# A change to a kernel

A Trainium2 kernel in raw Bass. Each change is traced through the code before it is run; then its result is given, and at the end why.

## The inputs

The reference program's inputs, by name, type and shape:

~~~text
r_item_emb_d128: float32 [2048, 128]
r_item_id: int32 [2048]
r_likes_level: int32 [2048]
r_views_level: int32 [2048]
r_item_seq: int32 [2048, 50]
L0_rec_item_table: float32 [91718, 128]
L0_rec_cate_table: float32 [11, 128]
L0_rec_mm_w: float32 [128, 128]
L0_rec_mm_b: float32 [128]
L0_rec_mm_ln_g: float32 [128]
L0_rec_mm_ln_b: float32 [128]
L0_rec_aw1: float32 [512, 64]
L0_rec_ab1: float32 [64]
L0_rec_aw2: float32 [64, 1]
L0_rec_ab2: float32 [1]
L0_rec_se_w1: float32 [5, 2]
L0_rec_se_b1: float32 [2]
L0_rec_se_w2: float32 [2, 5]
L0_rec_se_b2: float32 [5]
L0_rec_bil_W: float32 [4, 128, 128]
L0_rec_cross_K: float32 [2, 1920, 1920]
L0_rec_cross_bias: float32 [2, 1920]
L0_rec_w1: float32 [1920, 512]
L0_rec_b1: float32 [512]
L0_rec_ln1g: float32 [512]
L0_rec_ln1b: float32 [512]
L0_rec_w2: float32 [512, 256]
L0_rec_b2: float32 [256]
L0_rec_ln2g: float32 [256]
L0_rec_ln2b: float32 [256]
L0_rec_w3: float32 [256, 1]
L0_rec_b3: float32 [1]
~~~

## The kernel

This version passes the check below. Parts that the changes do not touch are left out, as marked.

~~~python
from contextlib import ExitStack
import concourse.bass as bass
from concourse import mybir
ALU = mybir.AluOpType
ACT = mybir.ActivationFunctionType
AX = mybir.AxisListType
F32 = mybir.dt.float32
F32R = mybir.dt.float32r
I32 = mybir.dt.int32
P = 128
EMB = 128
SEQ = 50
# ... lines 13 to 19 stand in the diff
NB = TPC * P
GRP = 10
SUB = 5
NG = SEQ // GRP
KG = 5
# ... lines 25 to 31 stand in the diff
H1 = 512
H2 = 256
RING = 4
WRING = 6
LOOK = RING - 1
FINAL = 9
SBUFS = 3
BANKS = 2
# ... lines 40 to 45 left out
DMA = 16
ROWS = {}
_at = 0
for _name, _n in (("mm_b", EMB), ("mm_g", EMB), ("mm_lb", EMB), ("ab1", HID), ("aw2", HID), ("b1", H1),
                  ("b2", H2), ("se_w1", 2 * FIELDS), ("se_b1", 2), ("se_w2", 2 * FIELDS), ("se_b2", FIELDS),
# ... lines 51 to 57 left out
for _name, _n in (("g1", 4), ("lb1", 4), ("g2", 2), ("lb2", 2), ("w3", 2 * TPC * TPC), ("cb", 2 * FEATS), ("ab1t", 1), ("aw2h", 2)):
    COLS[_name] = (_at, _at + _n)
    _at += _n
NCOLS = _at
# ... lines 62 to 76 stand in the diff
        self.fc = TILES[chunk - 1] if chunk else 0
# ... lines 78 to 108 stand in the diff
    ins.then_inc(sem, 1)
    eng.wait_ge(sem, 1).then_inc(sem, -1)
def build(nc, idx_d, table_d, cate_d, embT_d, rows_d, cols_d, mmw_d, aw1_d, bil_d, kx_d, w1_d, w2_d, out_d, ntiles):
    assert sum(TILES) == ntiles
    with ExitStack() as ctx:
        def sb(name, shape, dt=F32):
            return ctx.enter_context(nc.sbuf_tensor(name, shape, dt))
        def ps(name, shape):
            return ctx.enter_context(nc.psum_tensor(name, shape, F32))
        def sem(name):
            return ctx.enter_context(nc.semaphore(name))
# ... lines 120 to 122 left out
        xps = flat[:, 0:4 * 512].rearrange("p (k n) -> p k n", n=512)
        mps = xps[:, FCB, :]
        turns = flat[:, TURN * 512:(TURN + 3) * 512]
        tps10 = turns[:, 0:GRP * P]
        tps = turns[:, 0:SUB * P]
# ... lines 128 to 133 left out
        tps2 = spare[:, 0:SUB * P]
        gps2 = spare[:, SUB * P:(SUB + 1) * P]
        x_at = -(-nc.sbuf_base // 32) * 32
        x1f = sb("x1f", [P, TPC, FEATS, P])
        x0f = sb("x0f", [P, TPC, FEATS, P])
# ... lines 139 to 146 stand in the diff
        Wl = nc.alloc_sbuf_tensor_at("Wl", [P, WRING, KG * P], F32R, offset=raw_at)
        Wh = sb("Wh", [P, RING, KG * P], F32R)
        e = sb("e", [P, NG * GRP, EMB])
# ... lines 150 to 153 left out
        S = sb("S", [P, SBUFS, FIELDS, EMB])
# ... lines 155 to 160 left out
        nmax = sb("nmax", [P, NG + 1])
        corr = sb("corr", [P, NG + 1])
# ... lines 163 to 165 left out
        cb = tiny[:, 0:2]
# ... lines 167 to 185 left out
        dn = sb("dn", [P, TPC * H1 // P, P])
# ... lines 187 to 213 left out
        def col(name, k, n=1):
            a, _ = COLS[name]
            return cols[:, a + k:a + k + n]
# ... lines 217 to 222 left out
        idx_in = sem("idx_in")
# ... lines 224 to 229 left out
        img_stored = sem("img_stored")
        img_landed = [sem(f"img_landed{i}") for i in range(SBUFS)]
# ... lines 232 to 237 stand in the diff
        split_free = sem("split_free")
        hi_done = sem("hi_done")
# ... lines 240 to 243 left out
        x_ready = sem("x_ready")
        x0_free = sem("x0_free")
        bank_free = sem("bank_free")
        mm_done = sem("mm_done")
        xnew_ready = sem("xnew_ready")
# ... lines 249 to 251 left out
        e_landed = [sem(f"e_landed{i}") for i in range(NG)]
# ... lines 253 to 266 left out
        sum_done = sem("sum_done")
        scaled = sem("scaled")
# ... lines 269 to 288 left out
        logits_ready = sem("logits_ready")
        lexp_ready = sem("lexp_ready")
# ... lines 291 to 302 stand in the diff
        raw_final = e[:].rearrange("p s d -> p (s d)")
        hi_final = X1h[:].rearrange("p t f b -> p (t f b)")
        lo_final = X1l[:].rearrange("p t f b -> p (t f b)")
        def w1_order(c):
            return [b for b in W1_ORDER if b < TILES[c]]
        def raw_slot(w):
            return w % WRING
# ... lines 310 to 313 left out
        def by_tile(x, c):
            return x.rearrange("p (t b) -> p t b", b=P)[:, 0:TILES[c], :]
        def fresh(c, layer, n):
            return (x1f, x0f)[layer][:, 0:TILES[c], n, :]
        def e_sub(t, g, u, s):
            return e[:, groups(t)[g][0] + 2 * s + u, :]
        def landed(t, g):
            if (t, g) == (LAST, NG):
                return e_last, 2 * TAPER[NG][1] * DMA
            less = 2 * TAPER[NG][1] if g == NG - 1 and t >= LAST else 0
            return e_landed[g], ((t + 1) * GRP - less) * DMA
        block = ctx.enter_context(nc.Block())
        @block.sync
        def _(sp):
            sp.dma_start(idx_all[:, 0, :], idx_d[:, 0, :]).then_inc(idx_first, DMA)
            sp.dma_start(idx_all[:, 1:ntiles, :], idx_d[:, 1:ntiles, :]).then_inc(idx_in, DMA)
            sp.dma_start(dn[:].rearrange("p f b -> p (f b)"), embT_d).then_inc(img_in, DMA)
            sp.dma_start(mmw, mmw_d).then_inc(img_in, DMA)
            sp.dma_start(img_rows.rearrange("p q n -> p (q n)"), rows_d[:, 0:IMG_ROWS]).then_inc(img_in, DMA)
            sp.dma_start(rows[:], rows_d[:, IMG_ROWS:NROWS]).then_inc(consts_in, DMA)
            sp.dma_start(cols[:], cols_d).then_inc(consts_in, DMA)
            sp.dma_start(aw1, aw1_d.rearrange("(q p) n -> p q n", p=P)).then_inc(consts_in, DMA)
# ... lines 336 to 343 stand in the diff
                    for f in range(ENDING, TOTAL):
                        sp.dma_start(final_slot(raw_final, f), source(f)).then_inc(final_landed, DMA)
                if w >= WRING:
                    sp.wait_ge(w_free, 1).then_inc(w_free, -1)
                src = source(w)
                sp.dma_start(raw[:, raw_slot(w), 0:width(w)], src).then_inc(raw_landed[raw_slot(w)], DMA)
            sp.wait_ge(out_stored, CHUNKS * DMA)
        @block.gpsimd
        def _(pool):
# ... lines 353 to 367 left out
                gather(S[:, b, 1, :], cate_d, t, SEQ + 2, feat_landed[b])
            features(0)
# ... lines 370 to 377 stand in the diff
                        if freed:
                            pool.wait_ge(e_free, freed).then_inc(e_free, -freed)
# ... lines 380 to 382 left out
                        if t >= AHEAD and (s + 1) % SUB == 0:
                            pool.wait_ge(there, count - (GRP - s - 1) * DMA)
# ... lines 385 to 390 stand in the diff
            mm = nc.tensor.matmul
            def images():
                pe.wait_ge(img_in, 3 * DMA)
                for t in range(ntiles):
                    last = mm(xps[:, t // 4, (t % 4) * P:(t % 4 + 1) * P], dn[:, t, :], mmw, start=True, stop=True)
                last.then_inc(img_mm, 1)
            def transposes(t, g):
                pe.wait_ge(*landed(t, g))
                pe.wait_ge(tp_free, 1).then_inc(tp_free, -1)
                for s in range(groups(t)[g][1]):
                    last = nc.tensor.transpose(tps[:, s * P:(s + 1) * P], e_sub(t, g, 0, s), ident[:])
# ... lines 402 to 437 left out
            def head_share(t):
# ... lines 439 to 442 left out
                mm(mps[:, 2 * P:2 * P + 1], tT[:, par, :], avec[:], start=True, stop=True).then_inc(m_ready, 1)
            def tail_turn2(t):
                pe.wait_ge(se_ready, 1).then_inc(se_ready, -1)
                pe.wait_ge(tp2_free, 1).then_inc(tp2_free, -1)
                for f in range(FIELDS):
                    last = nc.tensor.transpose(tps2[:, f * P:(f + 1) * P], S[:, t % SBUFS, f, :], ident[:])
                last.then_inc(tp2_ready, 1)
            def tail_turn(t):
                pe.wait_ge(se_ready, 1).then_inc(se_ready, -1)
                pe.wait_ge(tp_free, 1).then_inc(tp_free, -1)
                for f in range(FIELDS):
                    last = nc.tensor.transpose(tps[:, f * P:(f + 1) * P], S[:, t % SBUFS, f, :], ident[:])
                last.then_inc(tp_ready, 1)
            def tail_bilinear(t):
                pe.wait_ge(seT_ready, 1).then_inc(seT_ready, -1)
                pe.wait_ge(bank4_free, 1).then_inc(bank4_free, -1)
                x = x0f[:, t] if t < TILES[0] else dn
# ... lines 460 to 509 stand in the diff
                    k = kg * KG + i
                    if n == 0:
                        pe.wait_ge(x_ready, 1).then_inc(x_ready, -1)
                    wh, wl = Wh[:, split_slot(w), i * P:(i + 1) * P], Wl[:, low, i * P:(i + 1) * P]
                    m0 = mm(out, wh, Xh[:, 0:T, k, :], start=(k == 0), stop=False)
                    m1 = mm(out, wh, Xl[:, 0:T, k, :], start=False, stop=False)
                    m2 = mm(out, wl, Xh[:, 0:T, k, :], start=False, stop=(k == FEATS - 1))
                    if i == 0:
# ... lines 518 to 525 stand in the diff
                T = TILES[-1]
                for f in range(FINAL):
                    k = FEATS - FINAL + f
                    if b == 0:
                        pe.wait_ge(final_ready, 1).then_inc(final_ready, -1)
                        pe.wait_ge(x_ready, 1).then_inc(x_ready, -1)
                    w = ENDING + f
                    out, xh, xl = xps[:, b, :], X0h[:, b, k, :], X0l[:, b, k, :]
                    mm(out, xh, final_slot(hi_final, w), start=False, stop=False)
                    mm(out, xh, final_slot(lo_final, w), start=False, stop=False)
                    last = mm(out, xl, final_slot(hi_final, w), start=False, stop=(k == FEATS - 1))
                    if k == FEATS - 1:
                        last.then_inc(mm_done, 1)
                    if f == 0 and b > 1:
                        fc_w2(b - 2, b - 2)
# ... lines 541 to 549 stand in the diff
                whole = FEATS - FINAL if c == CHUNKS - 1 else FEATS
                for k, b in [(k, b) for k in range(whole) for b in tiles]:
                    if b == tiles[0]:
                        pe.wait_ge(w_ready, 1).then_inc(w_ready, -1)
                        pe.wait_ge(x_ready, 1).then_inc(x_ready, -1)
                    if k == 0 and b < BANKS:
                        pe.wait_ge(bank_free, 1).then_inc(bank_free, -1)
                    elif k == 0 and b == FCB:
# ... lines 558 to 564 stand in the diff
                    m0 = mm(out, xh, Wh[:, s, 0:H1], start=(k == 0), stop=False)
                    m1 = mm(out, xh, Wl[:, low, 0:H1], start=False, stop=False)
                    m2 = mm(out, xl, Wh[:, s, 0:H1], start=False, stop=(k == FEATS - 1))
                    if b == tiles[0]:
                        m0.then_inc(split_free, 1)
                        if c + 1 < CHUNKS and k:
                            m1.then_inc(x0_free, 1)
                    if b == tiles[1]:
                        m0.then_inc(w_free, 1)
                    if k == FEATS - 1 and b == tiles[0]:
                        m2.then_inc(mm_done, 1)
                if c + 1 < CHUNKS:
                    m2.then_inc(mm_done, 1)
            def fc_turn1(j, bank=FCB):
                pe.wait_ge(h1n_ready, 1).then_inc(h1n_ready, -1)
                if bank == FCB:
# ... lines 581 to 591 left out
            def fc_turn2(js, bank=FCB):
# ... lines 593 to 595 left out
                for k in range(H2 // P):
                    for i, j in enumerate(js):
                        at = (len(js) * k + i) * P
# ... lines 599 to 609 left out
            def opening_step(p):
                if p.summed:
                    pe.wait_ge(hscore_free, 1).then_inc(hscore_free, -1)
                    score(hscore2, groups(p.summed[0])[p.summed[1]][1])
                if p.open:
                    hidden(False, groups(p.open[0])[p.open[1]][1])
                if p.pair is not None:
                    tail_bilinear(p.pair)
                if p.lift is not None:
                    tail_turn2(p.lift)
                if p.grp:
                    transposes(*p.grp)
                    transposes2(*p.grp, p.swing is not None)
                elif p.swing is not None:
                    head_turn()
                if p.share is not None:
# ... lines 626 to 632 stand in the diff
                    hidden()
                if p.pair is not None:
# ... lines 635 to 641 stand in the diff
                    fc_turn2(pairs(T)[0])
                if T > 2 and k == T + 4:
# ... lines 644 to 650 stand in the diff
                    head_share(p.share)
                if p.open:
                    score()
                if p.lift is not None:
                    tail_turn(p.lift)
            images()
            pe.wait_ge(ident_ok, 1)
            pe.wait_ge(consts_ok, 1)
            for p in opening:
# ... lines 660 to 665 stand in the diff
                w1_products(c)
            T = TILES[-1]
# ... lines 668 to 678 left out
        @block.scalar
        def _(act):
            af = nc.scalar.activation
            def done(ins):
                link(act, act_done, ins)
            def images():
                act.wait_ge(img_var, 1).then_inc(img_var, -1)
                af(img_sd, img_mv[:, :, 1], ACT.Sqrt, bias=eps[:]).then_inc(img_sd_ready, 1)
                act.wait_ge(img_norm, 1).then_inc(img_norm, -1)
                flat = dn[:].rearrange("p t n -> p (t n)")
                af(flat, flat, ACT.Gelu).then_inc(img_gelu, 1)
                act.wait_ge(img_gelu, 1).then_inc(img_gelu, -1)
                act.dma_start(img_d.rearrange("t p n -> p t n"), dn[:]).then_inc(img_stored, DMA)
# ... lines 692 to 707 left out
            def copy_eT2(swing, n):
                act.wait_ge(tp2_ready, 1).then_inc(tp2_ready, -1)
                act.wait_ge(eT_free, 1).then_inc(eT_free, -1)
                if swing is not None:
                    af(tT[:, swing % 2, :], gps2, ACT.Copy).then_inc(tT_ready, 1)
# ... lines 713 to 720 left out
            def exps(t, g):
                first, n = groups(t)[g]
                act.wait_ge(sc_ready, 1).then_inc(sc_ready, -1)
                if g:
                    af(corr[:, g:g + 1], nmax[:, g - 1:g], ACT.Exp, scale=-1.0, bias=nmax[:, g:g + 1])
                done(af(pw[:, g % 2, 0:2 * n], sc[:, first:first + 2 * n], ACT.Exp, bias=nmax[:, g:g + 1], accum_out=gsum[:, g:g + 1]))
                act.sem_inc(p_ready, 1)
            def weigh(t, g):
                first, n = groups(t)[g]
                for s in range(2 * n):
                    x = e[:, first + s, :]
                    last = af(x, x, ACT.Copy, scale=pw[:, g % 2, s:s + 1])
                last.then_inc(weighed, 1)
            def tail_gate():
                act.wait_ge(gate_ready, 1).then_inc(gate_ready, -1)
                af(g5[:], g5[:], ACT.Exp, scale=-1.0).then_inc(gexp_ready, 1)
# ... lines 737 to 749 stand in the diff
            def tail_store(t):
                act.wait_ge(dn_full, 1).then_inc(dn_full, -1)
                act.dma_start(dnn_d[t], dn[:, 0:FEATS, :]).then_inc(dnn_stored, DMA)
# ... lines 753 to 759 stand in the diff
                if w == ENDING:
                    act.wait_ge(final_landed, FINAL * DMA)
                af(final_slot(hi_final, w), final_slot(raw_final, w), ACT.Copy).then_inc(hi_done, 1)
            def rows_load(c):
                act.wait_ge(x1_free, 1).then_inc(x1_free, -1)
                act.wait_ge(dnn_stored, DMA * (BASE[c] + TILES[c] - TILES[0]))
                for i, (a, b) in enumerate(LOADS):
                    act.dma_start(x1f[:, 0:TILES[c], a:b, :],
                                  dnn_d[BASE[c]:BASE[c] + TILES[c], :, a:b, :].rearrange("t p f b -> p t f b")).then_inc(rows_landed[i], DMA)
            def r_hi(c, k):
# ... lines 770 to 772 left out
                act.wait_ge(x0_free, 1).then_inc(x0_free, -1)
                T = TILES[c]
                af(X0h[:, 0:T, k, :], x1f[:, 0:T, k, :], ACT.Copy).then_inc(hi_done, 1)
            def x_hi(c, layer, n):
                act.wait_ge(xnew_ready, 1).then_inc(xnew_ready, -1)
                Xh = X1h if layer == 0 else X0h
                af(Xh[:, 0:TILES[c], n, :], fresh(c, layer, n), ACT.Copy).then_inc(xhi_done, 1)
            def fc_sd(T):
                act.wait_ge(fvar_ready, 1).then_inc(fvar_ready, -1)
                af(fsd[:, 0:T], fmv[:, 0:T, 1], ACT.Sqrt, bias=eps[:]).then_inc(fsd_ready, 1)
            def fc_sd1(j):
                act.wait_ge(fvar_ready, 1).then_inc(fvar_ready, -1)
                af(fsd[:, j:j + 1], fmv[:, j, 1:2], ACT.Sqrt, bias=eps[:]).then_inc(fsd_ready, 1)
# ... lines 786 to 793 left out
            def fc_gelu2(js, bank=FCB):
# ... lines 795 to 800 left out
                if bank == FCB:
                    act.sem_inc(bank4_free, 1)
                act.sem_inc(g_ready, 1)
            def fc_exp(c):
# ... lines 805 to 808 left out
                done(af(probs[0:T, :], mps[0:T, 0:P], ACT.Exp, scale=-1.0, bias=neg_b3[0:T, :]))
# ... lines 810 to 813 left out
                act.dma_start(out_d[BASE[c]:BASE[c] + TILES[c], :], probs[0:TILES[c], :]).then_inc(out_stored, DMA)
# ... lines 815 to 822 stand in the diff
                if p.lift is not None:
                    tail_copy(p.lift, opened=True)
                if p.grp:
                    n = groups(p.grp[0])[p.grp[1]][1]
                    copy_eT(n)
                    copy_eT2(p.swing, n)
                elif p.swing is not None:
# ... lines 830 to 833 left out
                if p.gate is not None:
                    tail_gate()
            def step(p):
                c, k, T = p.chunk, p.k, p.fc
                if c and k == 0:
                    r_hi(c, FEATS - 1)
                if T and k == T + 6:
                    fc_exp(c - 1)
                if T and k == T + 7:
# ... lines 843 to 861 stand in the diff
                    copy_tT(p.swing)
                if T and k == T + 3:
# ... lines 864 to 878 stand in the diff
                            final_hi(f)
                    else:
                        if k == 0:
                            rows_load(c + 1)
                        for r in SPLITS.get(k, ()):
# ... lines 884 to 888 left out
            act.wait_ge(consts_ok, 1).then_inc(consts_ok, -1)
# ... lines 890 to 895 stand in the diff
                w1_stage(c)
# ... lines 897 to 917 left out
        def _(dve):
            v = nc.vector
            def done(ins):
                link(dve, dve_done, ins)
            def images():
# ... lines 923 to 940 left out
                v.tensor_tensor(dn[:], dn[:], wide(2), ALU.add).then_inc(img_norm, 1)
# ... lines 942 to 962 left out
            def times_target(t, n=SUB):
                par = t % 2
                dve.wait_ge(eT_ready, 2).then_inc(eT_ready, -2)
                if n == SUB:
                    v.tensor_tensor(teT[:].rearrange("p u (s b) -> p (u s) b", b=P), eT[:].rearrange("p u (s b) -> p (u s) b", b=P),
                                    tT[:, par:par + 1, :].to_broadcast([P, GRP, P]), ALU.mult).then_inc(te_ready, 1)
# ... lines 969 to 979 left out
            def softmax_max(t, g, scores=hscore):
# ... lines 981 to 990 left out
                v.tensor_scalar(nmax[:, g:g + 1], gmax[:], -1.0, before, ALU.mult, ALU.min).then_inc(sc_ready, 1)
# ... lines 992 to 1011 left out
            def tail_fold(t):
# ... lines 1013 to 1019 left out
                done(v.scalar_tensor_tensor(out=se10[:].rearrange("p (f j) -> p f j", j=2),
                                            in0=se2[:].rearrange("p (o j) -> p o j", o=1).to_broadcast([P, FIELDS, 2]),
                                            scalar=0.0, in1=w2v, op0=ALU.max, op1=ALU.mult))
                done(v.tensor_reduce(g5[:], se10[:].rearrange("p (f j) -> p f j", j=2), AX.X, ALU.add))
                done(v.tensor_tensor(g5[:], g5[:], row("se_b2"), ALU.add))
                dve.sem_inc(gate_ready, 1)
            def tail_gate_apply(t):
                b = t % SBUFS
                dve.wait_ge(gexp_ready, 1).then_inc(gexp_ready, -1)
                done(v.tensor_scalar(g5[:], g5[:], 1.0, None, ALU.add))
                done(v.reciprocal(g5[:], g5[:]))
                done(v.tensor_tensor(S[:, b, :, :], S[:, b, :, :],
                                     g5[:].rearrange("p (f o) -> p f o", o=1).to_broadcast([P, FIELDS, EMB]), ALU.mult))
                dve.sem_inc(se_ready, 1)
# ... lines 1034 to 1041 stand in the diff
                    v.tensor_tensor(x[:, at:at + n, :], x[:, i + 1:FIELDS, :],
                                    mps[:, i * P:(i + 1) * P].rearrange("p (o b) -> p o b", o=1).to_broadcast([P, n, P]),
                                    ALU.mult).then_inc(dve_done, 1)
# ... lines 1045 to 1054 stand in the diff
                v.tensor_tensor(Wl[:, rs, 0:n], raw[:, rs, 0:n], Wh[:, slot, 0:n].bitcast(F32),
                                ALU.subtract).then_inc(lo_done, 1)
# ... lines 1057 to 1063 left out
            def r_lo(c, k):
                T = TILES[c]
# ... lines 1066 to 1103 stand in the diff
                if layer == 1:
                    done(v.tensor_tensor(xn, xn, X1h[:, 0:T, n, :].bitcast(F32), ALU.add))
                    done(v.tensor_tensor(xn, xn, X1l[:, 0:T, n, :].bitcast(F32), ALU.add))
                dve.sem_inc(xnew_ready, 1)
# ... lines 1108 to 1124 stand in the diff
                done(v.bn_aggr(fmv[:, j, :], fstats[:]))
            def fc_rstd(T):
                dve.wait_ge(fsd_ready, 1).then_inc(fsd_ready, -1)
                done(v.reciprocal(frstd[:, 0:T], fsd[:, 0:T]))
            def fc_norm(j, x):
                return v.tensor_scalar(x, x, fmv[:, j, 0:1], frstd[:, j:j + 1], ALU.subtract, ALU.mult)
# ... lines 1131 to 1134 left out
            def fc_bias2(j, bank=FCB):
                dve.wait_ge(fmm_ready, 1).then_inc(fmm_ready, -1)
                done(v.tensor_tensor(h2(j), xps[:, bank, 0:H2], row("b2"), ALU.add))
                if bank == FCB:
# ... lines 1139 to 1150 left out
            def h1_bias(b):
                done(v.tensor_tensor(h1[:, b, :], xps[:, b, :], row("b1"), ALU.add))
                dve.sem_inc(bank_free if b < BANKS else bank4_free if b == FCB else tp_free, 1)
            def h1_rest(c):
                dve.wait_ge(mm_done, 1).then_inc(mm_done, -1)
                for b in w1_order(c)[1:]:
                    h1_bias(b)
            def opening_step(p):
# ... lines 1159 to 1162 left out
                if p.open:
                    hidden_max(p.open[0], groups(p.open[0])[p.open[1]][1])
                if p.grp:
                    times_target(p.grp[0], groups(p.grp[0])[p.grp[1]][1])
                if p.pair is not None:
                    tail_pairs(p.pair)
                for q in p.sums:
                    history(*q)
                if p.fold is not None:
                    tail_fold(p.fold)
                if p.gate is not None:
                    tail_gate_apply(p.gate)
                if p.aim is not None:
# ... lines 1176 to 1200 stand in the diff
                if p.open:
                    hidden_max(p.open[0])
                if p.summed:
# ... lines 1204 to 1219 stand in the diff
                    tail_gate_apply(p.gate)
                if p.fold is not None:
                    tail_fold(p.fold)
                if p.aim is not None:
# ... lines 1224 to 1234 left out
            def w1_stage(c):
                for k in range(FEATS):
# ... lines 1237 to 1240 left out
                    if k == FEATS - 1 and c + 1 < CHUNKS:
                        dve.wait_ge(mm_done, 1).then_inc(mm_done, -1)
# ... lines 1243 to 1253 left out
            dve.sem_inc(bank_free, BANKS)
# ... lines 1255 to 1260 left out
            part = x1f[:, 0, 2, 0:HID]
            done(v.tensor_tensor(part, A02[:, 0:HID], row("aw2"), ALU.mult))
            done(v.tensor_reduce(avec[:], part, AX.X, ALU.add))
            done(v.tensor_tensor(part, row("ab1"), row("aw2"), ALU.mult))
            done(v.tensor_reduce(aconst[:], part, AX.X, ALU.add))
            done(v.tensor_tensor(aconst[:], aconst[:], row("ab2"), ALU.add))
            done(v.tensor_scalar(neg_b3, row("b3"), -1.0, None, ALU.mult))
            done(v.tensor_scalar(row("se_w1"), row("se_w1"), 1.0 / EMB, None, ALU.mult))
            done(v.tensor_copy(A3[:], aw1[:, 3, :]))
            done(v.tensor_tensor(A12[:], aw1[:, 1, :], aw1[:, 2, :], ALU.subtract))
            done(v.tensor_scalar(col("cb", 0, FEATS), col("cb", 0, FEATS), 1.0, None, ALU.add))
            dve.sem_inc(consts_ok, 2)
            dve.wait_ge(idx_first, DMA)
            dve.wait_ge(idx_in, DMA)
# ... lines 1275 to 1280 stand in the diff
                w1_stage(c)
            c, T = CHUNKS - 1, TILES[-1]
# ... lines 1283 to 1285 left out
            def stats1(j):
                dve.wait_ge(mm_done, 1).then_inc(mm_done, -1)
# ... lines 1288 to 1313 left out
def kernel(**inputs):
# ... lines 1315 to 1319 left out
    tiles = batch // P
# ... lines 1321 to 1356 left out
~~~

## The check

Each version is built for the chip and then run in the instruction-level simulator with its race detector on. The run must end, and the outputs must be finite and agree with the reference within bounds. A version can fail by a data race, a semaphore race, a deadlock, NaN or inf, wrong values, a read of memory that it has not written, or a refusal by the build. The simulator fills memory that was never written with NaN and refuses most reads of bytes that still belong to an earlier tile.

## Change 1, to the kernel above

~~~diff
--- before.py
+++ after.py
@@ -13,7 +13,7 @@
 HID = 64
 FIELDS = 5
 FEATS = FIELDS + FIELDS * (FIELDS - 1) // 2
-TILES = (2, 4, 4, 4, 2)
+TILES = (4, 4, 4, 4)
 CHUNKS = len(TILES)
 BASE = tuple(sum(TILES[:c]) for c in range(CHUNKS))
 TPC = max(TILES)
@@ -25,7 +25,8 @@
 UNITS = FEATS // KG
 EVEN = tuple((g * GRP, SUB) for g in range(NG))
 TAPER = EVEN[:NG - 1] + (((NG - 1) * GRP, 3), ((NG - 1) * GRP + 6, 2))
-LAST = TILES[0] - 1
+OPEN = 1
+LAST = OPEN - 1
 AHEAD = TILES[0] + TILES[1]
 def groups(t):
     return TAPER if t == LAST else EVEN
@@ -62,15 +63,39 @@
 BLOCKS = 2 * FEATS * UNITS
 STREAM = BLOCKS + FEATS
 STEPS = 2 * FEATS
+PASSES = TILES[0] - 1
+KEPT = 8
+LOOSE = (FEATS - KEPT) * UNITS
+SHIFT = PASSES * LOOSE - KEPT * UNITS
+WHOLE = SHIFT + FEATS * UNITS
+HALVES = {5: (0, 1), 6: (2, 3), 7: (4, 5), 8: (6, 7)}
+HALVES.update({k: (k - 1,) for k in range(9, FEATS)})
 GROUP_STEPS = {
     4: [[1 + 6 * j + g for g in range(NG)] for j in range(4)],
+    0: [[s + g for g in range(NG)] for s in (1, 8, 14, 20)],
     3: [[1 + 8 * j + g + g // 3 for g in range(NG)] for j in range(3)],
     2: [[1 + 12 * j + 2 * g for g in range(NG)] for j in range(2)],
 }
 class Step:
-    def __init__(self, chunk, k):
+    def __init__(self, chunk, k, early=None):
         self.chunk, self.k = chunk, k
         self.layer, self.n = (None, None) if chunk is None else divmod(k, FEATS)
+        self.solo = early if early is not None else PASSES if chunk == 0 and self.layer == 0 else None
+        self.prev = self.last = None
+        if self.solo is not None:
+            self.last = (self.solo, self.n - 1) if self.n else (self.solo - 1, FEATS - 1) if self.solo else None
+        elif chunk is not None and (chunk, k) == (0, FEATS):
+            self.last = (PASSES, FEATS - 1)
+        elif chunk is not None:
+            self.prev = (chunk, self.layer, self.n - 1) if self.n else (chunk, 0, FEATS - 1) if self.layer else None
+        self.early = early is not None
+        self.split = ()
+        if chunk == 0 and not self.early and self.layer == 0:
+            self.split = HALVES.get(k, ())
+        elif self.prev:
+            self.split = (self.prev[2],)
+        elif (chunk, k) == (0, FEATS):
+            self.split = (FEATS - 1,)
         self.grp = self.open = self.summed = None
         self.fetch = self.aim = self.swing = self.share = self.neg = None
         self.fold = self.gate = self.lift = self.pair = None
@@ -78,31 +103,34 @@
         self.sums = []
 def make_plan():
     lead = 3
-    open_steps = lead + sum(len(groups(t)) for t in range(TILES[0])) + 4
+    open_steps = lead + sum(len(groups(t)) for t in range(OPEN)) + 4
+    early_steps = open_steps + PASSES * FEATS
     plan = [Step(None, k) for k in range(open_steps)]
+    plan += [Step(0, k, a) for a in range(PASSES) for k in range(FEATS)]
     for c in range(CHUNKS):
         plan += [Step(c, k) for k in range(STEPS)]
     where = []
-    for j in range(TILES[0]):
+    for j in range(OPEN):
         where.append([lead + NG * j + g for g in range(len(groups(j)))])
+    where += [[open_steps + FEATS * a + g for g in range(NG)] for a in range(PASSES)]
     for c in range(1, CHUNKS):
-        at = open_steps + STEPS * (c - 1)
-        where += [[at + k for k in ks] for ks in GROUP_STEPS[TILES[c]]]
+        at = early_steps + STEPS * (c - 1)
+        where += [[at + k for k in ks] for ks in GROUP_STEPS[TILES[c] if c > 1 else 0]]
     for t, ks in enumerate(where):
         for g, k in enumerate(ks):
             plan[k].grp = plan[k + 1].open = plan[k + 2].summed = (t, g)
             plan[k + 3 if (t, g) == (LAST, len(ks) - 2) else k + 2].sums.append((t, g))
         s, last = ks[0], ks[-1]
-        if t < TILES[0]:
+        if t < OPEN:
             fetch, aim, swing = max(s - 5, 0), s - 3, s - 2
         else:
             fetch, aim, swing = s - 6, s - 4, s - 1
         plan[fetch].fetch = plan[aim].aim = plan[swing].swing = plan[s - 1].share = plan[s].neg = t
-        gate = last + 2 if t < TILES[0] else last + 3
+        gate = last + 2 if t < OPEN else last + 3
         plan[last + 2].fold = plan[gate].gate = plan[gate + 1].lift = plan[gate + 2].pair = t
         if t >= SBUFS:
             assert fetch > where[t - SBUFS][-1] + (5 if where[t - SBUFS][-1] >= open_steps else 4)
-    return plan[:open_steps], [plan[open_steps + STEPS * c:open_steps + STEPS * (c + 1)] for c in range(CHUNKS)]
+    return plan[:open_steps], plan[open_steps:early_steps], [plan[early_steps + STEPS * c:early_steps + STEPS * (c + 1)] for c in range(CHUNKS)]
 LOADS = ((0, 8), (8, FEATS))
 SPLITS = {4: (0, 1), 5: (2, 3), 6: (4,), 7: (5,), 8: (6,), 9: (7,), 10: (8, 9), 11: (10,), 12: (11,), 13: (12,), 14: (13,)}
 def link(eng, sem, ins):
@@ -139,8 +167,11 @@
         assert nc.sbuf_base == x_at + 8 * TPC * FEATS * P
         X1l = nc.alloc_sbuf_tensor_at("X1l", [P, TPC, FEATS, P], F32R, offset=x_at)
         X0l = nc.alloc_sbuf_tensor_at("X0l", [P, TPC, FEATS, P], F32R, offset=x_at + 4 * TPC * FEATS * P)
-        X0h = sb("X0h", [P, TPC, FEATS, P], F32R)
-        X1h = sb("X1h", [P, TPC, FEATS, P], F32R)
+        kept_at = -(-nc.sbuf_base // 32) * 32
+        kept = sb("kept", [P, KEPT, FEATS, P])
+        assert nc.sbuf_base == kept_at + 8 * TPC * FEATS * P and KEPT == 2 * TPC
+        X1h = nc.alloc_sbuf_tensor_at("X1h", [P, TPC, FEATS, P], F32R, offset=kept_at)
+        X0h = nc.alloc_sbuf_tensor_at("X0h", [P, TPC, FEATS, P], F32R, offset=kept_at + 4 * TPC * FEATS * P)
         raw_at = -(-nc.sbuf_base // 32) * 32
         raw = sb("raw", [P, WRING, KG * P])
         assert nc.sbuf_base == raw_at + 4 * WRING * KG * P
@@ -232,6 +263,7 @@
         act_done = sem("act_done")
         dve_done = sem("dve_done")
         raw_landed = [sem(f"raw_landed{i}") for i in range(WRING)]
+        kept_landed = [sem(f"kept_landed{i}") for i in range(2)]
         w_free = sem("w_free")
         x1_free = sem("x1_free")
         rows_landed = [sem(f"rows_landed{i}") for i in range(2)]
@@ -291,12 +323,14 @@
         probs_ready = sem("probs_ready")
         out_stored = sem("out_stored")
         NCONST = 4
-        opening, chunks = make_plan()
-        TOTAL = CHUNKS * STREAM
+        opening, early, chunks = make_plan()
+        TOTAL = SHIFT + CHUNKS * STREAM
         def finals(k):
             return [ENDING + f for f in range(FINAL) if 1 + f // 2 == k]
         def width(w):
-            return KG * P if w % STREAM < BLOCKS else H1
+            return KG * P if w < WHOLE or (w - SHIFT) % STREAM < BLOCKS else H1
+        def bank(a, n):
+            return (a * FEATS + n + 1) % BANKS
         ENDING = TOTAL - FINAL
         def final_slot(x, w):
             return x[:, (w - ENDING) * H1:(w - ENDING + 1) * H1]
@@ -336,8 +370,13 @@
             sp.dma_start(bil[:], bil_d.rearrange("i d e -> d i e")).then_inc(late_in, DMA)
             sp.dma_start(w2[:], w2_d.rearrange("(k p) n -> p k n", p=P)).then_inc(late_in, DMA)
             def source(w):
-                b = w % STREAM
+                b = KEPT * UNITS + w % LOOSE if w < PASSES * LOOSE else (w - SHIFT) % STREAM
                 return kx_d[b] if b < BLOCKS else w1_d[(b - BLOCKS) * P:(b - BLOCKS + 1) * P, :]
+            for b in range(KEPT * UNITS):
+                if b > 1:
+                    sp.wait_ge(kept_landed[b % 2], b // 2 * DMA)
+                n, kg = divmod(b, UNITS)
+                sp.dma_start(kept[:, n, kg * KG:(kg + 1) * KG, :].rearrange("p f b -> p (f b)"), kx_d[b]).then_inc(kept_landed[b % 2], DMA)
             for w in range(ENDING):
                 if w == TOTAL - STREAM + 2 * WRING:
                     sp.wait_ge(e_done, 1)
@@ -370,8 +409,6 @@
             for t in range(ntiles):
                 for g, (first, n) in enumerate(groups(t)):
                     if g == 2 and t + 1 < ntiles and t != LAST:
-                        if t == 0:
-                            pool.wait_ge(idx_in, DMA)
                         features(t + 1)
                     if t:
                         freed = 2 if (t, g) == (LAST + 1, NG - 1) else 0 if (t, g) == (LAST, NG) else 1
@@ -385,6 +422,7 @@
                     if t < AHEAD and g:
                         pool.wait_ge(*landed(t, g - 1))
                 if t == LAST:
+                    pool.wait_ge(idx_in, DMA)
                     features(t + 1)
         @block.tensor
         def _(pe):
@@ -460,50 +498,39 @@
                 for i in range(4):
                     last = mm(mps[:, i * P:(i + 1) * P], bil[:, i, :], x[:, i, :], start=True, stop=True)
                 last.then_inc(m_ready, 1)
-            def first_products(layer, n, kg):
-                x, T = (x0f, x1f)[layer], TILES[0]
-                out = by_tile(xps[:, (layer * FEATS + n) % BANKS, :], 0)
+            def solo_products(a, n, kg):
+                out = xps[:, bank(a, n), 0:P]
                 if kg == 0:
                     pe.wait_ge(bank_free, 1).then_inc(bank_free, -1)
-                w = (layer * FEATS + n) * UNITS + kg
-                rs = raw_slot(w)
-                pe.wait_ge(raw_landed[rs], DMA).then_inc(raw_landed[rs], -DMA)
+                if n < KEPT:
+                    def block(i):
+                        return kept[:, n, kg * KG + i, :]
+                else:
+                    w = a * LOOSE + (n - KEPT) * UNITS + kg
+                    rs = raw_slot(w)
+                    pe.wait_ge(raw_landed[rs], DMA).then_inc(raw_landed[rs], -DMA)
+                    def block(i):
+                        return raw[:, rs, i * P:(i + 1) * P]
                 for i in range(KG):
                     k = kg * KG + i
                     if n == 0:
                         pe.wait_ge(x_ready, 1).then_inc(x_ready, -1)
-                    last = mm(out, raw[:, rs, i * P:(i + 1) * P], x[:, 0:T, k, :], start=(k == 0), stop=(k == FEATS - 1))
-                    if i == 0 and w:
+                    last = mm(out, block(i), x0f[:, a, k, :], start=(k == 0), stop=(k == FEATS - 1))
+                    if i == 0 and n >= KEPT and w:
                         last.then_inc(w_free, 1)
                 if kg == UNITS - 1:
                     last.then_inc(mm_done, 1)
-            def first_w1():
-                T, tiles = TILES[0], w1_order(0)
-                assert T == 2 == BANKS
-                for k in range(FEATS):
-                    w = BLOCKS + k
-                    rs = raw_slot(w)
-                    pe.wait_ge(raw_landed[rs], DMA).then_inc(raw_landed[rs], -DMA)
-                    pe.wait_ge(x_ready, 1).then_inc(x_ready, -1)
-                    for b in tiles:
-                        if k == 0:
-                            pe.wait_ge(bank_free, 1).then_inc(bank_free, -1)
-                        last = mm(xps[:, b, :], x0f[:, b, k, :], raw[:, rs, 0:H1], start=(k == 0), stop=(k == FEATS - 1))
-                        if b == tiles[0]:
-                            last.then_inc(w_free, 1)
-                        if b == tiles[1] and k < FEATS - 1:
-                            last.then_inc(x0_free, 1)
-                last.then_inc(mm_done, 2)
-            def products(c, layer, n, kg):
-                if c == 0:
-                    first_products(layer, n, kg)
+            def products(p, kg):
+                if p.solo is not None:
+                    solo_products(p.solo, p.n, kg)
                     return
+                c, layer, n = p.chunk, p.layer, p.n
                 Xh, Xl = (X0h, X0l) if layer == 0 else (X1h, X1l)
                 T = TILES[c]
                 out = by_tile(xps[:, (layer * FEATS + n) % BANKS, :], c)
                 if kg == 0:
                     pe.wait_ge(bank_free, 1).then_inc(bank_free, -1)
-                w = c * STREAM + (layer * FEATS + n) * UNITS + kg
+                w = SHIFT + c * STREAM + (layer * FEATS + n) * UNITS + kg
                 low = raw_slot(w)
                 pe.wait_ge(w_ready, 1).then_inc(w_ready, -1)
                 for i in range(KG):
@@ -518,8 +545,7 @@
                         m0.then_inc(split_free, 1)
                         if c and layer == 0 and n == 0 and kg == 0:
                             m1.then_inc(x0_free, 1)
-                        if w:
-                            m2.then_inc(w_free, 1)
+                        m2.then_inc(w_free, 1)
                 if kg == UNITS - 1:
                     m2.then_inc(mm_done, 1)
             def final_products(b):
@@ -541,9 +567,6 @@
                     if f == 5 and b:
                         fc_turn1(b - 1, b - 1)
             def w1_products(c):
-                if c == 0:
-                    first_w1()
-                    return
                 T = TILES[c]
                 assert T > 1
                 tiles = w1_order(c)
@@ -558,7 +581,7 @@
                         pe.wait_ge(bank4_free, 1).then_inc(bank4_free, -1)
                     elif k == 0:
                         pe.wait_ge(tp_free, 1).then_inc(tp_free, -1)
-                    w = c * STREAM + BLOCKS + k
+                    w = SHIFT + c * STREAM + BLOCKS + k
                     s, low = split_slot(w), raw_slot(w)
                     out = xps[:, b, :]
                     xh, xl = X0h[:, b, k, :], X0l[:, b, k, :]
@@ -626,7 +649,7 @@
                     head_share(p.share)
             def step(p):
                 T, k = p.fc, p.k
-                products(p.chunk, p.layer, p.n, 0)
+                products(p, 0)
                 if T and 2 <= k < T + 2:
                     fc_turn1(k - 2)
                 if p.open:
@@ -635,7 +658,7 @@
                     tail_bilinear(p.pair)
                 if p.grp:
                     transposes10(*p.grp)
-                products(p.chunk, p.layer, p.n, 1)
+                products(p, 1)
                 if p.swing is not None:
                     head_turn()
                 if T and k == T + 3:
@@ -644,7 +667,7 @@
                     fc_turn2(pairs(T)[1])
                 if T and k == T + 5:
                     fc_w3(T)
-                products(p.chunk, p.layer, p.n, 2)
+                products(p, 2)
                 if T and 2 <= k < T + 2:
                     fc_w2(k - 2)
                 if p.share is not None:
@@ -660,6 +683,10 @@
                 if p.lift == 0:
                     pe.wait_ge(late_in, 2 * DMA)
                 opening_step(p)
+            for i in range(2):
+                pe.wait_ge(kept_landed[i], KEPT * UNITS // 2 * DMA)
+            for p in early:
+                step(p)
             for c in range(CHUNKS):
                 for p in chunks[c]:
                     step(p)
@@ -737,13 +764,14 @@
             def tail_copy(t, opened=False):
                 if t > TILES[0]:
                     act.wait_ge(dnn_stored, DMA * (t - TILES[0]))
+                x = x0f[:, t, 0:FIELDS, :] if t < TILES[0] else dn[:, 0:FIELDS, :]
                 if opened:
                     act.wait_ge(tp2_ready, 1).then_inc(tp2_ready, -1)
-                    done(af(x0f[:, t, 0:FIELDS, :].rearrange("p s b -> p (s b)"), tps2, ACT.Copy))
+                    done(af(x.rearrange("p s b -> p (s b)"), tps2, ACT.Copy))
                     act.sem_inc(tp2_free, 1)
                 else:
                     act.wait_ge(tp_ready, 1).then_inc(tp_ready, -1)
-                    done(af(dn[:, 0:FIELDS, :].rearrange("p s b -> p (s b)"), tps, ACT.Copy))
+                    done(af(x.rearrange("p s b -> p (s b)"), tps, ACT.Copy))
                     act.sem_inc(tp_free, 1)
                 act.sem_inc(S_free, 1)
                 act.sem_inc(seT_ready, 1)
@@ -753,7 +781,7 @@
             def w_hi(w):
                 rs, n = raw_slot(w), width(w)
                 act.wait_ge(raw_landed[rs], DMA).then_inc(raw_landed[rs], -DMA)
-                if w >= STREAM + LOOK:
+                if w >= WHOLE + LOOK:
                     act.wait_ge(split_free, 1).then_inc(split_free, -1)
                 af(Wh[:, split_slot(w), 0:n], raw[:, rs, 0:n], ACT.Copy).then_inc(hi_done, 1)
             def final_hi(w):
@@ -815,8 +843,8 @@
             def load_table(func):
                 done(af(warm, eps[:], func))
             def unit(c, b):
-                if STREAM <= c * STREAM + b + LOOK < ENDING:
-                    w_hi(c * STREAM + b + LOOK)
+                if WHOLE <= SHIFT + c * STREAM + b + LOOK < ENDING:
+                    w_hi(SHIFT + c * STREAM + b + LOOK)
             def opening_step(p):
                 if p.fetch is not None:
                     head_fetch(p.fetch)
@@ -843,19 +871,21 @@
                     fc_out(c - 1)
                 if p.pair is not None:
                     tail_copy(p.pair)
-                unit(c, 3 * k)
+                if not p.early:
+                    unit(c, 3 * k)
                 if p.fetch is not None:
                     head_fetch(p.fetch)
                 if p.summed:
                     exps(*p.summed)
                     weigh(*p.summed)
-                if c and (p.n or p.layer):
-                    x_hi(*((c, p.layer, p.n - 1) if p.n else (c, 0, FEATS - 1)))
+                for n in p.split:
+                    x_hi(c, p.prev[1] if p.prev else 0, n)
                 if p.grp:
                     copy_eT10()
                 if p.gate is not None:
                     tail_gate()
-                unit(c, 3 * k + 1)
+                if not p.early:
+                    unit(c, 3 * k + 1)
                 if T and 2 <= k < T + 2:
                     fc_gelu1(k - 2)
                 if p.swing is not None:
@@ -864,15 +894,16 @@
                     fc_gelu2(pairs(T)[0])
                 if T > 2 and k == T + 4:
                     fc_gelu2(pairs(T)[1])
-                unit(c, 3 * k + 2)
-                if p.pair is not None:
+                if not p.early:
+                    unit(c, 3 * k + 2)
+                if p.pair is not None and p.pair >= TILES[0]:
                     tail_store(p.pair)
                 if T and k in (1, T + 2):
                     fc_sd(T)
             def w1_stage(c):
                 for k in range(FEATS):
                     unit(c, BLOCKS + k)
-                    if c and k == 0:
+                    if k == 0:
                         x_hi(c, 1, FEATS - 1)
                     if c == CHUNKS - 1:
                         for f in finals(k):
@@ -890,6 +921,8 @@
             images()
             for p in opening:
                 opening_step(p)
+            for p in early:
+                step(p)
             for c in range(CHUNKS):
                 for p in chunks[c]:
                     step(p)
@@ -1034,8 +1067,6 @@
             def tail_pairs(t):
                 x = x0f[:, t] if t < TILES[0] else dn
                 dve.wait_ge(m_ready, 1).then_inc(m_ready, -1)
-                if t == LAST:
-                    dve.sem_inc(x_ready, FIELDS)
                 at = FIELDS
                 for i in range(4):
                     n = FIELDS - 1 - i
@@ -1045,10 +1076,10 @@
                     at += n
                 dve.wait_ge(dve_done, 4).then_inc(dve_done, -4)
                 dve.sem_inc(bank4_free, 1)
-                if t >= TILES[0]:
+                if t < TILES[0]:
+                    dve.sem_inc(x_ready, FEATS)
+                else:
                     dve.sem_inc(dn_full, 1)
-                elif t == LAST:
-                    dve.sem_inc(x_ready, FEATS - FIELDS)
             def w_lo(w):
                 rs, slot, n = raw_slot(w), split_slot(w), width(w)
                 dve.wait_ge(hi_done, 1).then_inc(hi_done, -1)
@@ -1066,38 +1097,28 @@
                 dve.wait_ge(hi_done, 1).then_inc(hi_done, -1)
                 v.tensor_tensor(X0l[:, 0:T, k, :], x1f[:, 0:T, k, :], X0h[:, 0:T, k, :].bitcast(F32),
                                 ALU.subtract).then_inc(x_ready, 1)
-            def first_scale(layer, n):
-                T = TILES[0]
+            def solo_scale(a, n):
                 dve.wait_ge(mm_done, 1).then_inc(mm_done, -1)
-                v.scalar_tensor_tensor(out=(x1f, x0f)[layer][:, 0:T, n, :], in0=by_tile(xps[:, (layer * FEATS + n) % BANKS, :], 0),
-                                       scalar=col("cb", layer * FEATS + n), in1=x0f[:, 0:T, n, :], op0=ALU.add, op1=ALU.mult).then_inc(scaled, 1)
-            def first_end(layer, n):
-                T = TILES[0]
+                v.scalar_tensor_tensor(out=x1f[:, a, n, :], in0=xps[:, bank(a, n), 0:P], scalar=col("cb", n), in1=x0f[:, a, n, :],
+                                       op0=ALU.add, op1=ALU.mult).then_inc(scaled, 1)
+            def solo_end(a, n):
                 dve.wait_ge(scaled, 1).then_inc(scaled, -1)
                 dve.sem_inc(bank_free, 1)
-                if layer == 1:
-                    done(v.tensor_tensor(x0f[:, 0:T, n, :], x0f[:, 0:T, n, :], x1f[:, 0:T, n, :], ALU.add))
-                dve.sem_inc(x_ready, 1)
-                if layer == 1 and n == FEATS - 1:
-                    dve.sem_inc(x1_free, 1)
+                if a == PASSES and n >= TPC - 1:
+                    dve.sem_inc(xnew_ready, TPC if n == TPC - 1 else 1)
             def x_sum(c, layer, n):
+                T = TILES[c]
                 if c == 0:
                     return
-                T = TILES[c]
                 v.tensor_tensor(fresh(c, layer, n), X0h[:, 0:T, n, :].bitcast(F32), X0l[:, 0:T, n, :].bitcast(F32),
                                 ALU.add).then_inc(sum_done, 1)
             def x_scale(c, layer, n):
-                if c == 0:
-                    first_scale(layer, n)
-                    return
-                dve.wait_ge(sum_done, 1).then_inc(sum_done, -1)
+                if c:
+                    dve.wait_ge(sum_done, 1).then_inc(sum_done, -1)
                 dve.wait_ge(mm_done, 1).then_inc(mm_done, -1)
                 v.scalar_tensor_tensor(out=fresh(c, layer, n), in0=by_tile(xps[:, (layer * FEATS + n) % BANKS, :], c), scalar=col("cb", layer * FEATS + n),
                                        in1=fresh(c, layer, n), op0=ALU.add, op1=ALU.mult).then_inc(scaled, 1)
             def x_end(c, layer, n):
-                if c == 0:
-                    first_end(layer, n)
-                    return
                 T, xn = TILES[c], fresh(c, layer, n)
                 dve.wait_ge(scaled, 1).then_inc(scaled, -1)
                 dve.sem_inc(bank_free, 1)
@@ -1108,17 +1129,15 @@
                 if layer == 1 and n == FEATS - 1 and c + 1 < CHUNKS:
                     dve.sem_inc(x1_free, 1)
             def x_lo(c, layer, n):
-                if c == 0:
-                    return
                 T = TILES[c]
                 Xh, Xl = (X1h, X1l) if layer == 0 else (X0h, X0l)
                 dve.wait_ge(xhi_done, 1).then_inc(xhi_done, -1)
                 v.tensor_tensor(Xl[:, 0:T, n, :], fresh(c, layer, n), Xh[:, 0:T, n, :].bitcast(F32), ALU.subtract).then_inc(x_ready, 1)
             def unit(c, b):
-                if STREAM <= c * STREAM + b + LOOK < ENDING:
-                    w_lo(c * STREAM + b + LOOK)
+                if WHOLE <= SHIFT + c * STREAM + b + LOOK < ENDING:
+                    w_lo(SHIFT + c * STREAM + b + LOOK)
             def unit_out(c, b):
-                if STREAM <= c * STREAM + b + LOOK < ENDING:
+                if WHOLE <= SHIFT + c * STREAM + b + LOOK < ENDING:
                     w_out()
             def fc_stats(j, x):
                 done(v.bn_stats(fstats[:], x))
@@ -1176,25 +1195,30 @@
                     head_aim(p.aim)
             def step(p):
                 c, k, T = p.chunk, p.k, p.fc
-                prev = (c, p.layer, p.n - 1) if p.n else (c, 0, FEATS - 1) if p.layer else None
                 if c and k == 0:
                     r_lo(c, FEATS - 1)
-                if prev:
-                    x_sum(*prev)
+                if p.prev:
+                    x_sum(*p.prev)
                 if p.summed:
                     softmax_max(*p.summed)
                 if T and k == 0:
                     h1_rest(c - 1)
-                unit(c, 3 * k)
-                if prev:
-                    x_scale(*prev)
-                unit_out(c, 3 * k)
+                if not p.early:
+                    unit(c, 3 * k)
+                if p.last:
+                    solo_scale(*p.last)
+                elif p.prev:
+                    x_scale(*p.prev)
+                if not p.early:
+                    unit_out(c, 3 * k)
                 if T and 3 <= k < T + 3:
                     fc_bias2(k - 3)
                 if p.neg is not None:
                     head_neg(p.neg)
-                if prev:
-                    x_end(*prev)
+                if p.last:
+                    solo_end(*p.last)
+                elif p.prev:
+                    x_end(*p.prev)
                 if T and k == T + 2:
                     fc_stats(T - 1, h2(T - 1))
                     dve.sem_inc(fvar_ready, 1)
@@ -1204,16 +1228,19 @@
                     history(*p.summed)
                     if p.summed == (ntiles - 1, NG - 1):
                         dve.sem_inc(e_done, 1)
-                unit(c, 3 * k + 1)
-                if prev:
-                    x_lo(*prev)
-                unit_out(c, 3 * k + 1)
+                if not p.early:
+                    unit(c, 3 * k + 1)
+                for n in p.split:
+                    x_lo(c, p.prev[1] if p.prev else 0, n)
+                if not p.early:
+                    unit_out(c, 3 * k + 1)
                 if p.pair is not None:
                     tail_pairs(p.pair)
                 if p.grp:
                     times_target(p.grp[0])
-                unit(c, 3 * k + 2)
-                unit_out(c, 3 * k + 2)
+                if not p.early:
+                    unit(c, 3 * k + 2)
+                    unit_out(c, 3 * k + 2)
                 if T and k == T + 6:
                     fc_probs(c - 1)
                 if p.gate is not None:
@@ -1275,6 +1302,8 @@
             images()
             for p in opening:
                 opening_step(p)
+            for p in early:
+                step(p)
             for c in range(CHUNKS):
                 for p in chunks[c]:
                     step(p)
~~~

### Trace

1. Hunks in order.
 - `TILES` becomes (4,4,4,4), so CHUNKS=4 and TPC stays 4. `OPEN=1`, LAST=0, AHEAD=8.
 - New constants: PASSES=3, KEPT=8, LOOSE=7*3=21, SHIFT=63-24=39, WHOLE=39+45=84.
 - `Step` gains solo, prev, last and split. `make_plan` adds 45 early steps.
 - X1h and X0h move onto a new buffer `kept`. Semaphores `kept_landed[2]` are added.
 - SP loads 24 kept blocks before the raw stream.
 - Pool's wait on idx_in moves.
 - PE gets `solo_products`; `first_products` and `first_w1` go. `products` and `w1_products` use SHIFT.
 - ACT: tail_copy, unit, x_hi and tail_store change conditions.
 - DVE: `solo_scale` and `solo_end` replace `first_scale` and `first_end`; x_lo now runs for c=0.

2. Plan. lead=3 and groups(0)=TAPER (6 groups), so open_steps=3+6+4=13.
 - Tile 0: groups 3..8, fold and gate 10, lift 11, pair 12, inside the opening.
 - Tile 1: groups 13..17, pair 22. Tile 2: 28..32, pair 37. Tile 3: 43..47, pair 52.
 - Passes start at 13, 28, 43 and 58, so every pair precedes its pass.
 - Chunk 0 lists tile 4 at 1..5, tile 5 at 8..12, tile 6 at 14..18, tile 7 at 20..24. Tile 7's pair falls at 24+5=29, the last step of 30.
 - S reuse assert: t=4 gives 53>17+5; t=7 gives 72>63+5; t=10 gives 95>82+5. It holds.

3. Space and aliases. `kept` takes 8*15*128*4=61440 bytes, and X1h plus X0h took 2*30720, so there is no growth. X1h covers kept[0..3] and X0h covers kept[4..7]. Whether a left-out view (`mmw`, `img_rows`) lies in the old X1h or X0h cannot be seen; the printed scratch `part` is in x1f, which is first overwritten after the opening.

4. Are the kept loads safely counted? b=0 and 1 go unawaited on separate semaphores; b=2 follows `sp.wait_ge(kept_landed[b % 2], b // 2 * DMA)`, 16; b=23 waits for 176. Each semaphore has one DMA in flight, as the Trainium skill's DMA page asks. PE waits for 12*16=192 on both before any early step. Every kept byte has landed.

5. Raw numbering. Pass a, feature n uses w=a*21+(n-8)*3+kg: pass 0 is 0..20, pass 2 is 42..62, pass 3 is 63..83. Layer 1 starts at 39+45=84=WHOLE. `source(63)` gives 63-39=24, and `source(21)` gives 24+0. `width` gives 640 below 84. For w_free, solo signals once per w>=1 at i==0, after w-1's matmuls, and the split code signals once per w from 84. SP's load of w=6 takes w=1's signal, so slot 0 is free. The numbering agrees on all engines.

6. Can ACT steal a landing meant for PE? w_hi(84) is issued by `unit(0,42)` at step 14 and waits on raw_landed[0], which w=78 also raises. By x_hi at step 13, ACT knows only that n=12 is done, which is w=77. That alone would leave w=78 open. Step 13 also has tile 6's swing (s-1=13): PE issues `head_turn()` after `products(p, 1)`, hence after consuming 78 and 79, and ACT runs `copy_tT(p.swing)` before step 14. Its body is left out, but it copies that turn's result, so it must follow it. For w=85 and 86, x_hi(13) needs n=13 done (w=80). For w=87, tile 6's group at step 14 gives transposes10 after w=81 and copy_eT10 behind it. For w=88, x_hi(14) needs w=83. The late starts 8 and 14 supply exactly these links.

7. Does x_hi overwrite kept while PE still reads it? HALVES first calls x_hi(0,0,0) at step 5, writing X1h[:,0:4,0], which lies in kept[0..3]. `if a == PASSES and n >= TPC - 1` gives four xnew_ready at n=3, step 4, after that product's mm_done. The tensor engine page says matmuls complete in program order, so reads of kept 0..3 are over. Counts: 4+11=15 given; 2+2+2+2+6+1=15 taken. Feature 7 is wanted at step 8 and released by solo_end(7) at step 8. X0h, over kept[4..7], is written only after layer 1 products.

8. Values. solo_scale writes x1f[:,a,n] from x0f[:,a,n]; x_lo then writes X1l in place over x1f, feature by feature, with all four passes complete for that n. x0f keeps the unsplit input, so layer 1 x_scale for c=0 needs no x_sum: in1=x0f is right. x_end adds X1h and X1l, and X0l overwrites x0f only afterwards.

9. Banks. bank(a,n)=(15a+n+1)%2: pass 0 starts in 1, n=14 is in 1, pass 1 starts in 0. bank(3,14)=0, then layer 1 n=0 is 15%2=1. Alternation never breaks, and bank_free starts at 2 with one return per scale, after `scaled`.

10. Does the handover deadlock? w=84's load needs the 79th w_free, PE step 13 kg 1, which needs bank_free from solo_end(11) at DVE step 12. w=86 needs w=81, behind solo_end(12) at step 13. w_hi(87) needs split_free from w=84's first matmul, which needs only X1 feature 0 and solo_end(13) at step 14. DVE waits on nothing later than itself. No cycle.

11. W1 for c=0. mm_done gets two increments, as first_w1's `then_inc(mm_done, 2)` gave. x0_free gets 14 for k=1..14 and one from chunk 1, matching 15 r_hi. ACT now calls x_hi(0,1,14) at k==0; the matching DVE lines are left out, but old chunk 0 needed x_scale and x_end there too. rows_load(1) waits for 4*16 dnn_stored, tiles 4..7, each stored by `p.pair >= TILES[0]`.

12. Gathers. features(1) now follows `pool.wait_ge(idx_in, DMA)` at t==LAST=0. Tile 0 releases six groups, and freed=2 at (1,4) takes the extra one. x_ready gets 15 per pair and PE takes 15 per pass.

13. Ending. The last chunk now has 4 tiles. final_products has branches for b>1, and raw_final, hi_final and lo_final need 4608 of 6400 and 7680 elements. out_stored expects 4*16. The DVE and ACT halves for b=2,3 are left out and stay a residual risk.

14. Weighing. No fault is met in the printed lines. The riskiest access is x_hi's write over kept blocks, closed by the xnew_ready release at n=TPC-1; next is raw_landed[0] at w=84, closed by the step 13 swing. Unseen aliases of X1h and the four-tile ending keep some doubt. The forecast is that the version passes.

Verdict before the run: it passes the check (chance of passing: 75 in 100).

### Result

The version passed the check. It also gave the right result on a Trainium2 chip.

## Why change 1 passed

A near version failed with a semaphore race:

~~~text
SemaphoreRace: SP (I-70) waits for semaphore $125 kept_landed >= 16, which can be met by SP (I-67) (incremented it to 16) and also by SP (I-68) (incremented it to 32): on hardware the wait may pass after either.
~~~

From that version to this one:

~~~diff
--- before.py
+++ after.py
@@ -264,5 +264,5 @@
         dve_done = sem("dve_done")
         raw_landed = [sem(f"raw_landed{i}") for i in range(WRING)]
-        kept_landed = sem("kept_landed")
+        kept_landed = [sem(f"kept_landed{i}") for i in range(2)]
         w_free = sem("w_free")
         x1_free = sem("x1_free")
@@ -375,7 +375,7 @@
             for b in range(KEPT * UNITS):
                 if b > 1:
-                    sp.wait_ge(kept_landed, (b - 1) * DMA)
+                    sp.wait_ge(kept_landed[b % 2], b // 2 * DMA)
                 n, kg = divmod(b, UNITS)
-                sp.dma_start(kept[:, n, kg * KG:(kg + 1) * KG, :].rearrange("p f b -> p (f b)"), kx_d[b]).then_inc(kept_landed, DMA)
+                sp.dma_start(kept[:, n, kg * KG:(kg + 1) * KG, :].rearrange("p f b -> p (f b)"), kx_d[b]).then_inc(kept_landed[b % 2], DMA)
             for w in range(ENDING):
                 if w == TOTAL - STREAM + 2 * WRING:
@@ -410,6 +410,4 @@
                 for g, (first, n) in enumerate(groups(t)):
                     if g == 2 and t + 1 < ntiles and t != LAST:
-                        if t == 0:
-                            pool.wait_ge(idx_in, DMA)
                         features(t + 1)
                     if t:
@@ -425,4 +423,5 @@
                         pool.wait_ge(*landed(t, g - 1))
                 if t == LAST:
+                    pool.wait_ge(idx_in, DMA)
                     features(t + 1)
         @block.tensor
@@ -685,5 +684,6 @@
                     pe.wait_ge(late_in, 2 * DMA)
                 opening_step(p)
-            pe.wait_ge(kept_landed, KEPT * UNITS * DMA)
+            for i in range(2):
+                pe.wait_ge(kept_landed[i], KEPT * UNITS // 2 * DMA)
             for p in early:
                 step(p)
~~~

The new bytes most exposed are the 24 kept blocks, which PE reads on the strength of a count. SP keeps two loads in flight: b=0 and b=1 go out unawaited, and each later one waits first.

The near version counted both loads on one semaphore. At b=2 its `sp.wait_ge(kept_landed, (b - 1) * DMA)` asked for 16 with two loads outstanding. The message says that value can come from I-67 or from I-68, likely b=0 and b=1. The DMA page gives the reason: up to 16 engines add their increments independently, so 16 on a shared semaphore names no finished load. It asks for one semaphore per in-flight slot.

`kept_landed[b % 2], b // 2 * DMA` does that. b=2 waits for 16 on semaphore 0, which only b=0 has raised. b=23 waits for 11*16=176 on semaphore 1, after eleven loads there. PE then asks both for 12*16=192, every block.

In the near version SP's wait guarded no reused bytes, and PE's full 24*16=384 still meant every load had landed. For the kept blocks the refusal therefore likely protects a rule and not data; no chip run of the near version is shown.

The diff also mends a second fault, which the message does not name. With `LAST` at 0 the near version's `if t == 0:` stands under `t != LAST` and is never reached, so no printed line makes Pool wait for `idx_in` before `features(1)`. The moved wait restores that order, as step 12 saw.

Later, x_hi's writes over `kept` are held by `dve.sem_inc(xnew_ready, TPC if n == TPC - 1 else 1)`, which follows feature 3's mm_done.

The trace in hindsight. The forecast was right, and step 4 decided it: it gave 16 at b=2, 176 at b=23 and 192 for PE, and noted one load in flight per semaphore. All three recount.

Step 6 is false where it says "The late starts 8 and 14 supply exactly these links". Both links it cites, the swing at 13 and the group at 14, are tile 6's, from start 14; start 8 gives tile 5's groups 8 to 12. Its conclusion stands.

Step 10 is too strong where it says that w=84's first matmul "needs only X1 feature 0 and solo_end(13)": `products` also waits on `w_ready` for w=84's split. That split belongs to step 14 on ACT and DVE, ahead of w_hi(87) at step 15, so no cycle follows.

Step 14 ranked x_hi over kept as riskiest, while the near run broke at step 4's place.

Steps 3, 11 and 13 left open the unseen aliases, the DVE w1 lines and the four-tile ending. The pass settles those for the simulator, and the chip's right result for that run; step 6 rested partly on the body of `copy_tT`, left out.

To carry over. When a change adds a stream of DMA loads with more than one in flight, check that each intermediate wait can be met only by the load it names; with two in flight, alternate two semaphores and recount each one's share, the consumer's total included.
